# Transformer block: layer norm, causal attention, gated feed-forward, residual sum

A Trainium2 kernel in raw Bass, and a series of changes to it. Each change is traced through the code, then its result is given.

`fast_path` normalises `x`, projects it to queries, keys and values, runs causal softmax attention in `NU` score units (ten per group of heads), and adds the attention output and a gated feed-forward result to the residual in `res`. Each engine has its own program that walks the same unit index `n` up to `LAST`. PSUM banks 0 to 3 rotate over score units, 4 and 5 over gate and up products, and 6 and 7 over the remaining jobs through `job_bank`. Outside the feed-forward, operands are held as high and low fp16 parts, so that three fp16 products stand for one finer product, and probabilities reach `pt` through DMA transposes. Between the engine programs of `fast_path`, all order comes from named counting semaphores, which each program awaits through `Waits`; a flag computed at the end sends unsuitable inputs to `general_path`.

## The inputs

The reference program's inputs, by name, type and shape:

~~~text
L0_attn_x: float32 [16, 512, 512]
L0_attn_w_qkv: float32 [1536, 512]
L0_attn_b_qkv: float32 [1536]
L0_attn_w_out: float32 [512, 512]
L0_attn_b_out: float32 [512]
L0_ffn_gate_w: float32 [1408, 512]
L0_ffn_up_w: float32 [1408, 512]
L0_ffn_down_w: float32 [512, 1408]
L0_ffn_gate_s: float32 [1408]
L0_ffn_up_s: float32 [1408]
L0_ffn_down_s: float32 [512]
~~~

## The kernel

This version passes the check below. Parts that the changes do not touch are left out, as marked.

~~~python
from contextlib import ExitStack
import concourse.bass as bass
from concourse import mybir
ACT = mybir.ActivationFunctionType
ALU = mybir.AluOpType
AX = mybir.AxisListType
F32 = mybir.dt.float32
F16 = mybir.dt.float16
I32 = mybir.dt.int32
D = 512
S = 512
NG = 4
HPG = 4
INTER = 1408
NI = INTER // 128
EPS = 1e-5
XS = 2.0 ** 11
WS = 2.0 ** 13
QS = 2.0 ** 4
PS = 2.0 ** 15
HS = 2.0 ** 4
MASK = -1.0e30
U = 10
NSB = 4
NHT = 14
NSTAT = 8
class Waits:
    def __init__(self, eng):
        self.eng = eng
        self.seen = {}
    def wait_ge(self, sem, value):
        if value > self.seen.get(sem.name, 0):
            self.eng.wait_ge(sem, value)
            self.seen[sem.name] = value
def fused_block(nc, x, w_qkv, b_qkv, w_out, b_out, gate, up, down, gate_s, up_s, down_s, out):
    B = x.shape[0]
    args = (B, x, w_qkv, b_qkv, w_out, b_out, gate, up, down, gate_s, up_s, down_s, out)
    with ExitStack() as ctx:
        flag, stored = fast_path(nc, ctx, *args)
        general = nc.values_load(flag[0:1, 0:1], min_val=0, max_val=3)
        stored()
    with nc.If(general > 0), ExitStack() as ctx:
        general_path(nc, ctx, *args)
    nc.end_ifs()
def segs(u):
    p, k = divmod(u, 5)
    if k < 2:
        return [(2 * p + k, 3, 0)]
    if k < 4:
        return [(2 * p + k - 2, 2, 0), (2 * p + k - 2, 0, 384)]
    return [(2 * p, 1, 0), (2 * p + 1, 1, 256)]
def fast_path(nc, ctx, B, x, w_qkv, b_qkv, w_out, b_out, gate, up, down, gate_s, up_s, down_s, out):
    sb = lambda name, shape, dt: ctx.enter_context(nc.sbuf_tensor(name, shape, dt))
    sem = lambda name: ctx.enter_context(nc.semaphore(name))
    NGRP = 4 * B
    NU = U * NGRP
    NF = 2 * NI * B
# ... lines 58 to 67 left out
    def carve(n):
        parts[0] += n
        return small[:, parts[0] - n:parts[0]]
    bq, gsh, cis, half, ones = (carve(n) for n in (12, NI, NI, 1, 1))
    st_m, st_s, st_r, most, fl = (carve(n) for n in (2 * NSTAT, 2 * NSTAT, 2 * NSTAT, 20, 5))
    lst = [carve(9) for _ in range(4)]
    tests = carve(6 * NI)
# ... lines 75 to 78 left out
    vv = sb("vv", [128, 2, 4, 512], F16)
    q32 = [sb(f"q32_{i}", [128, 512], F32) for i in range(2)]
    qkp = [sb(f"qkp{i}", [128, 4, 512], F16) for i in range(2)]
    stk = [sb(f"stk{i}", [96, 4, 2, 512], F16) for i in range(2)]
    phl = [[sb(f"phl{i}", [128, 2, 2, 128 * (i + 1)], F16)] for i in range(3)]
    phl.append([sb(f"phl3_{p}", [128, 2, 2, 512], F16) for p in range(2)])
    pt = [sb(f"pt{i}", [128, 52, 128], F16) for i in range(2)]
    ft = [sb(f"ft{i}", [128, 256], F32) for i in range(3)]
    fh = [sb(f"fh{i}", [128, 256], F32) for i in range(3)]
    ht = sb("ht", [128, NHT, 2, 256], F16)
    x0 = [ht[:, NHT - 8 + 2 * t:NHT - 6 + 2 * t].rearrange("p a b c -> p (a b c)").bitcast(F32) for t in range(4)]
    att = sb("att", [128, 2, 4, 512], F16)
    res = [sb(f"res{i}", [128, 512], F32) for i in range(4)]
    dtmp = q32[0]
    xin = [sb(f"xin{i}", [128, 512], F32) for i in range(2)]
    xhl = [sb(f"xhl{i}", [128, 2, 512], F16) for i in range(2)]
    bank = [ctx.enter_context(nc.psum_tensor(f"bank{i}", [128, 512], F32)) for i in range(8)]
    s_s, s_qk, s_v, s_av, s_o, s_gu, s_dn, s_oe, s_flag = (sem("s_" + n) for n in ("s", "qk", "v", "av", "o", "gu", "dn", "oe", "flag"))
    a_exp, a_rec, a_hi, a_q32, a_vh, a_a32, a_ft, a_up, a_xh, a_w, a_wo, a_ms = (sem("a_" + n) for n in ("exp", "rec", "hi", "q32", "vh", "a32", "ft", "up", "xh", "w", "wo", "ms"))
    v_max, v_rc, v_lo, v_fa, v_fh, v_vl, v_oy, v_dd = (sem("v_" + n) for n in ("max", "rc", "lo", "fa", "fh", "vl", "oy", "dd"))
    v_bn, v_bna, v_var, v_xs, v_xl, v_w, v_wo, v_peak, v_most, v_chk, v_end = (
        sem("v_" + n) for n in ("bn", "bna", "var", "xs", "xl", "w", "wo", "peak", "most", "chk", "end"))
    p_qh, p_ql, p_ah, p_al, p_fm, p_hh, p_fl, p_res, p_dy = (sem("p_" + n) for n in ("qh", "ql", "ah", "al", "fm", "hh", "fl", "res", "dy"))
    p_rs, p_xh, p_w, p_ne, p_set = (sem("p_" + n) for n in ("rs", "xh", "w", "ne", "set"))
    d_small = [sem(f"d_small{i}") for i in range(5)]
    d_w = [sem(f"d_w{i}") for i in range(12)]
    d_ffn = [sem(f"d_ffn{i}") for i in range(15)]
    d_x0 = [sem(f"d_x0{i}") for i in range(4)]
    d_xin = [sem(f"d_xin{i}") for i in range(2)]
    d_xT = [sem(f"d_xT{i}") for i in range(4)]
    d_stk = [sem(f"d_stk{i}") for i in range(4)]
    d_pt = [[sem(f"d_pt{i}")] for i in range(3)] + [[sem(f"d_pt3_{p}") for p in range(2)]]
    d_res = [sem(f"d_res{i}") for i in range(4)]
    d_last = sem("d_last")
    d_y = [sem(f"d_y{i}") for i in range(4)]
    F_WIN = ((2, 2, 4, 5), (0, 2, 4, 5, 8), (0, 2, 4, 5, 7, 8), (0, 0, 2, 3, 4, 5, 8))
    F_FIRST = 1
    f_at = {}
    f = F_FIRST
    for n in range(NU):
        G, k = divmod(n, U)
        for where in (2, 4, 5, 7, 8, 9) if G == 0 else F_WIN[G % 4]:
            if k == where and f < NF:
                f_at[n] = f_at.get(n, ()) + (f,)
                f += 1
    assert f == NF
    AV_K, QK_K = 4, (3, 6)
    v_at, o_at, d_at = {}, {}, {}
    for b in range(B):
        if b == 0:
            v_at[0] = (0, 1, 0)
            v_at[1] = (0, 1, 1)
        else:
            v_at[40 * b] = (b, 0, 0)
            v_at[40 * b + 1] = (b, 0, 1)
            v_at[40 * b + 17] = (b, 1, 0)
            v_at[40 * b + 29] = (b, 1, 1)
        for t, k in enumerate((19, 21, 37, 39) if b < B - 1 else (19, 21, 40, 41)):
            d_at[40 * b + k] = (b, t)
        if b < B - 1:
            for t, k in enumerate((47, 48, 49, 51)):
                o_at[40 * b + k] = (b, t)
    av_at = {U * (G + 1) + AV_K: G for G in range(NGRP)}
    avs_ahead = {bt: sum(n < m for n in av_at) for m, bt in d_at.items()}
    ds_ahead = {G: sum(n < m for n in d_at) for m, G in av_at.items()}
    qk_at = {U * G + (1 if G % 4 == 3 and c == 0 else QK_K[c]): (G + 2, c) for G in range(NGRP - 2) for c in range(2)}
    norm_at = {}
    for b in range(1, B):
        for t in range(4):
            norm_at[40 * b - 40 + 4 * t + (3 if b == 1 else 0)] = (b, t)
    ffn_names = [(name, k) for k in range(NI) for name in ("wg", "wu", "wd")]
    check_at = {40 * (1 + c // 4) + (18, 22, 26, 30)[c % 4]: c for c in range(3 * NI)}
    peak_at = {80 + 12 * c: c for c in range(3 * NI)}
    wout_at = {(20, 24, 28, 32)[k]: k for k in range(4)}
    xin_load_at, xin_turn, xin_free, xin_reader = {}, {}, {}, [None, None]
    later = [(n - (4 if n < 4 else 3), ("norm", *v)) for n, v in norm_at.items()] + [(n - 3, ("check", c)) for n, c in check_at.items()]
    for n, what in sorted(later + [(n - 3, ("wout", k)) for n, k in wout_at.items()]):
        i = what[-1] % 2
# ... lines 157 to 164 left out
    LAST = NU + 6
# ... lines 166 to 169 left out
    def job(name, drain, value):
        j = len(drained)
        job_bank[name] = bank[6 + j % 2]
        job_free[name] = drained[j - 2] if j > 1 else None
        drained.append((drain, value))
# ... lines 175 to 199 left out
    NCH = len(chunks)
# ... lines 201 to 211 left out
    def xn_waits(w, b, tiles=(0, 1, 2, 3)):
        for t in tiles:
            w.wait_ge(d_xT[t], 16 * (b + 1))
    def tensor_program(eng):
        w = Waits(eng)
        mm = lambda o, lhs, rhs, start, stop, **k: eng.matmul(o, lhs, rhs, start=start, stop=stop, skip_group_check=True, **k)
        def scores(n):
            G, u = divmod(n, U)
            st, bk = stk[G % 2], bank[n % NSB]
            w.wait_ge(d_stk[2 * (G % 2) + u // 5], 96 * (G // 2 + 1))
            w.wait_ge(v_lo, n - NSB + 1)
            for j, qt, off in segs(u):
                W = 128 * (qt + 1)
                i = mm(bk[:, off:off + W], st[:, j, 0, 128 * qt:128 * qt + 128], st[:, j, 1, 0:W], True, True)
            i.then_inc(s_s, 1)
        def job_bank_free(name):
            if job_free[name]:
                w.wait_ge(*job_free[name])
            return job_bank[name]
        def qk(G, c):
            b, g = divmod(G, 4)
            m, xt = g + 4 * c, xnT[b % 2]
            w.wait_ge(*ready["wqkv", m])
            xn_waits(w, b)
            bk = job_bank_free(("qk", G, c))
            for kt in range(4):
                for wp, xp in ((0, 0), (0, 1), (1, 0)):
                    i = mm(bk[:, :], wqkv[:, wp, m, kt], xt[:, 4 * xp + kt], kt == 0 and not wp and not xp, kt == 3 and wp == 1)
            i.then_inc(s_qk, 1)
        def v(b, hf, tp):
            xt = xnT[b % 2]
            w.wait_ge(*ready["wqkv", 8 + 2 * hf])
            w.wait_ge(*ready["wqkv", 9 + 2 * hf])
            xn_waits(w, b, (2 * tp, 2 * tp + 1))
            bk = job_bank_free(("v", b, hf, tp))
            for tl in range(2):
                for kt in range(4):
                    for wp, xp in ((0, 0), (1, 0), (0, 1)):
                        i = mm(bk[:, 256 * tl:256 * tl + 256], xt[:, 4 * xp + kt, 128 * (2 * tp + tl):128 * (2 * tp + tl) + 128],
                               wqkv[:, wp, 8 + 2 * hf:10 + 2 * hf, kt], kt == 0 and not wp and not xp, kt == 3 and xp == 1)
            i.then_inc(s_v, 1)
        def av(G):
            b, g = divmod(G, 4)
            for qt in range(3):
                w.wait_ge(d_pt[qt][0], 16 * (2 * G + 2))
            for p in range(2):
                w.wait_ge(d_pt[3][p], 16 * (G + 1))
            w.wait_ge(v_vl, 4 * b + 2 * (g // 2) + 2)
            bk = job_bank_free(("av", G))
            for kt in range(4):
                for k, (vp, pp) in enumerate(((0, 0), (1, 0), (0, 1))):
                    for j in range(4):
                        step = 12 + 2 * (j % 2) + pp
                        a = step * kt + 2 * (j % 2) + pp + kt
                        i = mm(bk[32 * j:32 * j + 32, 128 * kt:512], vv[:, vp, kt, 128 * g + 32 * j:128 * g + 32 * j + 32],
                               pt[j // 2][:, a:a + step * (3 - kt) + 1:step, :], kt == 0 and k == 0, kt == 3 and k == 2,
                               tile_position=(0, 32 * j))
            i.then_inc(s_av, 1)
        def out_products(bk, t, lo, hi):
            prods = [(kt, ap, wp) for kt in range(4) for ap, wp in ((0, 0), (0, 1), (1, 0))]
            for kt, ap, wp in prods[lo:hi]:
                i = mm(bk[:, :], att[:, ap, kt, 128 * t:128 * t + 128], wout[:, wp, kt], kt == 0 and not ap and not wp, kt == 3 and ap == 1)
            return i
        def early_products(t, lo, hi):
            w.wait_ge(p_al, 4 * B - 2)
            if hi > 6:
                w.wait_ge(p_al, 4 * B - 1)
            if t < 2:
                w.wait_ge(v_fh, NF // 2)
                w.wait_ge(v_fa, NF)
            else:
                w.wait_ge(v_lo, NU - 5 + t)
            i = out_products(early_bank[t], t, lo, hi)
            if hi == 9:
                i.then_inc(s_oe, 1)
        def o(b, t):
            for k in range(4):
                w.wait_ge(*ready["wout", k])
            w.wait_ge(p_al, 4 * b + 4)
            bk = job_bank_free(("o", b, t))
            out_products(bk, t, 0, 12).then_inc(s_o, 1)
        def gate_up(f):
# ... lines 294 to 303 left out
            for z, wt in enumerate((wg, wu)):
                for kt in range(4):
                    for xp in range(2):
                        i = mm(bk[:, 256 * z:256 * z + 256], wt[:, k, kt], xt[:, 4 * xp + kt, 256 * hf:256 * hf + 256],
                               kt == 0 and xp == 0, kt == 3 and xp == 1)
            i.then_inc(s_gu, 1)
        def down_product(b, t):
            f0 = 22 * b + 11 * (t // 2)
            for k in range(NI):
                w.wait_ge(*ready["wd", k])
            w.wait_ge(p_fl, f0 + NI)
            bk = job_bank_free(("d", b, t))
            for k in range(NI):
                for pp in range(2):
                    i = mm(bk[:, :], ht[:, (f0 + k) % NHT, pp, 128 * (t % 2):128 * (t % 2) + 128], wd[:, k],
                           k == 0 and pp == 0, k == NI - 1 and pp == 1)
            i.then_inc(s_dn, 1)
        v(0, 0, 0)
# ... lines 322 to 328 left out
        for n in range(LAST):
            if n < NU:
                scores(n)
            for t, lo, hi in early_at.get(n, ()):
                early_products(t, lo, hi)
            if n in d_at:
                down_product(*d_at[n])
            if n in av_at:
                av(av_at[n])
            for t in early_behind_av.get(n, ()):
                early_products(t, 0, 9)
            if n in qk_at:
                qk(*qk_at[n])
            if n in v_at:
                v(*v_at[n])
            if n in o_at:
                o(*o_at[n])
            for f in f_at.get(n, ()):
                gate_up(f)
        w.wait_ge(v_chk, 1)
        w.wait_ge(v_lo, NU)
        eng.matmul(bank[3][0:1, 0:3], ones[:, :], flag_p[:, 0:3], start=True, stop=True).then_inc(s_flag, 1)
        w.wait_ge(s_oe, 4)
        w.wait_ge(p_al, 4 * B)
        for t in range(4):
            out_products(early_bank[t], t, 9, 12).then_inc(s_o, 1)
    def scalar_program(eng):
        w = Waits(eng)
        def weight(n):
            w.wait_ge(d_w[n], 16)
            eng.activation(flat(wqkv[:, 0, chunks[n]]), stage[n], ACT.Copy, scale=WS).then_inc(a_w, 1)
        def wout_high(k):
            w.wait_ge(d_xin[k % 2], 16 * xin_turn["wout", k])
            eng.activation(wout[:, 0, k], xin[k % 2][:, :], ACT.Copy, scale=WS).then_inc(a_wo, 1)
        def count_misses(c):
            w.wait_ge(p_ne, c + 1)
            eng.activation(xin[c % 2][:, :], xin[c % 2][:, :], ACT.Abs, accum_out=miss[:, c:c + 1]).then_inc(a_ms, 1)
        def tanh(f):
            k = f % NI
            w.wait_ge(p_set, 7)
            if f >= 3:
                w.wait_ge(*((p_fm, (f - 1) // 2) if f % 2 == 0 else (v_fh, (f - 1) // 2)))
            w.wait_ge(s_gu, f + 1)
            eng.activation(ft[f % 3][:, :], bank[4 + f % 2][:, 0:256], ACT.Tanh, scale=gsh[:, k:k + 1]).then_inc(a_ft, 1)
            if f % 2:
                w.wait_ge(p_set, 8)
                w.wait_ge(p_fl, f - 2)
                eng.activation(fh[f % 3][:, :], bank[4 + f % 2][:, 256:512], ACT.Copy, scale=cis[:, k:k + 1]).then_inc(a_up, 1)
        def drain_qk(G, c):
            m = G % 4 + 4 * c
            w.wait_ge(p_set, 7)
            w.wait_ge(p_ql, 2 * G + c)
            w.wait_ge(s_qk, 2 * G + c + 1)
            eng.activation(q32[1][:, :], job_bank["qk", G, c][:, :], ACT.Identity, bias=bq[:, m:m + 1],
                           scale=QS / (XS * WS)).then_inc(a_q32, 1)
        def drain_av(G):
            g = G % 4
            w.wait_ge(p_al, G)
            w.wait_ge(p_dy, ds_ahead[G])
            w.wait_ge(s_av, G + 1)
            eng.activation(q32[0][:, :], job_bank["av", G][:, :], ACT.Identity, bias=bq[:, 8 + g:9 + g], scale=1.0 / PS).then_inc(a_a32, 1)
        def v_high(b, hf, tp):
            psum = job_bank["v", b, hf, tp][:, :].rearrange("p (a f) -> p a f", a=2)
            if b:
                w.wait_ge(s_av, 4 * (b - 1) + 2 * hf + 2)
            w.wait_ge(s_v, 4 * b + 2 * hf + tp + 1)
            eng.activation(vv[:, 0, 2 * tp:2 * tp + 2, 256 * hf:256 * hf + 256], psum, ACT.Copy, scale=QS / (XS * WS)).then_inc(a_vh, 1)
        def high(n):
            G, u = divmod(n, U)
            pb = bank[n % NSB]
            if n < 2:
                w.wait_ge(d_xT[2], 16)
                w.wait_ge(d_xT[3], 16)
            for j, qt, off in segs(u):
                w.wait_ge(*((d_pt[3][j // 2], 16 * G) if qt == 3 else (d_pt[qt][0], 16 * (2 * G + j // 2))))
            if n % 2 == 0:
                c0 = 2 * (n % NSTAT)
                w.wait_ge(v_rc, n // 2 + 1)
                eng.activation(st_r[:, c0:c0 + 4], st_r[:, c0:c0 + 4], ACT.Copy, scale=PS).then_inc(a_rec, 1)
            w.wait_ge(a_rec, n // 2 + 1)
            for k, (j, qt, off) in enumerate(segs(u)):
                c, W = 2 * (n % NSTAT) + k, 128 * (qt + 1)
                i = eng.activation(part(qt, j)[:, j % 2, 0], pb[:, off:off + W], ACT.Copy, scale=st_r[:, c:c + 1])
            i.then_inc(a_hi, 1)
        def exponent(n):
            pb = bank[n % NSB]
            w.wait_ge(v_max, n + 1)
            for k, (j, qt, off) in enumerate(segs(n % U)):
                c, W = 2 * (n % NSTAT) + k, 128 * (qt + 1)
                i = eng.activation(pb[:, off:off + W], pb[:, off:off + W], ACT.Exp, bias=st_m[:, c:c + 1], scale=-1.0,
                                   accum_out=st_s[:, c:c + 1])
            i.then_inc(a_exp, 1)
        for t in range(4):
            hl = xhl[t][:, 0] if t < 2 else phl[3][0][:, t - 2, 0]
            w.wait_ge(v_xs, t + 1)
            eng.activation(hl, x0[t], ACT.Copy).then_inc(a_xh, 1)
            weight(t)
        for n in range(4, 7):
# ... lines 427 to 440 left out
        for n in range(LAST):
            for f in f_at.get(n - 1, ()):
                tanh(f)
            if n - 1 in qk_at:
                drain_qk(*qk_at[n - 1])
            if n - 1 in v_at:
                v_high(*v_at[n - 1])
            if n - 1 in av_at:
                drain_av(av_at[n - 1])
            if 2 <= n <= NU + 1:
                high(n - 2)
            if n < NU:
                exponent(n)
            if n - 1 in check_at:
                count_misses(check_at[n - 1])
            if n in wout_at:
                wout_high(wout_at[n])
    def vector_program(eng):
        w = Waits(eng)
        def weight_low(n):
            w.wait_ge(a_w, n + 1)
            m = chunks[n]
            eng.scalar_tensor_tensor(flat(wqkv[:, 1, m]), stage[n], WS, flat(wqkv[:, 0, m]), ALU.mult, ALU.subtract).then_inc(v_w, 1)
        def wout_low(k):
            w.wait_ge(a_wo, k + 1)
            eng.scalar_tensor_tensor(wout[:, 1, k], xin[k % 2][:, :], WS, wout[:, 0, k], ALU.mult, ALU.subtract).then_inc(v_wo, 1)
        def statistics(i, t, xi):
            st = lst[t]
            eng.bn_stats(st[:, 0:6], xi).then_inc(v_bn, 1)
            w.wait_ge(v_bn, i + 1)
            eng.bn_aggr(st[:, 6:8], st[:, 0:6]).then_inc(v_bna, 1)
            w.wait_ge(v_bna, i + 1)
            eng.tensor_scalar(st[:, 5:6], st[:, 7:8], EPS, 1.0 / (XS * XS), op0=ALU.add, op1=ALU.mult).then_inc(v_var, 1)
        def scaled(i, t, xi):
            st = lst[t]
            w.wait_ge(p_rs, i + 1)
            eng.tensor_scalar(xi, xi, st[:, 6:7], st[:, 8:9], op0=ALU.subtract, op1=ALU.mult).then_inc(v_xs, 1)
        def reciprocals(n):
            c0 = 2 * (n % NSTAT)
            if n == 0:
                w.wait_ge(p_set, 3)
            w.wait_ge(a_exp, n + 2)
            eng.reciprocal(st_r[:, c0:c0 + 4], st_s[:, c0:c0 + 4]).then_inc(v_rc, 1)
        def maximum(n):
            bk = bank[n % NSB]
            if n == 0:
                w.wait_ge(p_set, 2)
            w.wait_ge(s_s, n + 1)
            for k, (j, qt, off) in enumerate(segs(n % U)):
                c, W = 2 * (n % NSTAT) + k, 128 * (qt + 1)
                i = eng.tensor_tensor_reduce(
                    out=bk[:, off:off + W], in0=bk[:, off:off + W], in1=mask[:, 512 - W:512],
                    scale=-(32.0 ** -0.5) / (QS * QS), scalar=3.0e38, op0=ALU.add, op1=ALU.min, accum_out=st_m[:, c:c + 1])
            i.then_inc(v_max, 1)
        def low(n):
            pb = bank[n % NSB]
            w.wait_ge(a_hi, n + 1)
            for k, (j, qt, off) in enumerate(segs(n % U)):
                c, W = 2 * (n % NSTAT) + k, 128 * (qt + 1)
                i = eng.scalar_tensor_tensor(part(qt, j)[:, j % 2, 1], pb[:, off:off + W], st_r[:, c:c + 1], part(qt, j)[:, j % 2, 0],
                                             ALU.mult, ALU.subtract)
            i.then_inc(v_lo, 1)
        def hidden(f):
            k = f % NI
            tt, hh, bk = ft[f % 3], fh[f % 3], bank[4 + f % 2]
            w.wait_ge(a_ft, f + 1)
            if f % 2:
                w.wait_ge(a_up, f // 2 + 1)
            eng.scalar_tensor_tensor(tt[:, :], tt[:, :], 1.0, bk[:, 0:256], ALU.add, ALU.mult).then_inc(v_fa, 1)
            if f % 2 == 0:
                w.wait_ge(p_set, 8)
                w.wait_ge(p_fl, f - 2)
                w.wait_ge(v_fa, f + 1)
                eng.scalar_tensor_tensor(hh[:, :], bk[:, 256:512], cis[:, k:k + 1], tt[:, :], ALU.mult, ALU.mult).then_inc(v_fh, 1)
        def v_low(b, hf, tp):
            psum = job_bank["v", b, hf, tp][:, :].rearrange("p (a f) -> p a f", a=2)
            half_of = lambda p: vv[:, p, 2 * tp:2 * tp + 2, 256 * hf:256 * hf + 256]
            w.wait_ge(a_vh, 4 * b + 2 * hf + tp + 1)
            eng.scalar_tensor_tensor(half_of(1), psum, QS / (XS * WS), half_of(0), ALU.mult, ALU.subtract).then_inc(v_vl, 1)
        def out_add(b, t):
            bk = job_bank["o", b, t] if b < B - 1 else early_bank[t]
            w.wait_ge(p_dy, 4 * b + t + 1)
            w.wait_ge(s_o, 4 * b + t + 1)
            eng.scalar_tensor_tensor(res[t][:, :], bk[:, :], 1.0 / (QS * WS), res[t][:, :], ALU.mult, ALU.add).then_inc(v_oy, 1)
        def down_scale(b, t):
            w.wait_ge(p_set, 9)
            w.wait_ge(p_dy, 4 * b + t)
            w.wait_ge(p_al, avs_ahead[b, t])
            w.wait_ge(s_dn, 4 * b + t + 1)
            eng.tensor_tensor(dtmp[:, :], job_bank["d", b, t][:, :], dsc[:, :], ALU.mult).then_inc(v_dd, 1)
        def check_most(i):
            if i < 16:
                src = flat(wqkv[:, 0, i]) if i < 12 else wout[:, 0, i - 12]
                w.wait_ge(*ready[("wqkv", i) if i < 12 else ("wout", i - 12)])
            else:
                src = (bq[:, :], cis[:, :], dsc[:, :])[i - 16]
            eng.tensor_reduce(most[:, i:i + 1], src, AX.X, ALU.max, apply_absolute_value=True).then_inc(v_most, 1)
        def check_peak(c):
            name, k = ffn_names[c]
            w.wait_ge(*ready[name, k])
            src = {"wg": flat(wg[:, k]), "wu": flat(wu[:, k]), "wd": wd[:, k]}[name]
            eng.tensor_reduce(peak[:, c:c + 1], src, AX.X, ALU.max, apply_absolute_value=True).then_inc(v_peak, 1)
        def check_end():
            col = lambda a, b=None: most[:, a:(b or a + 1)]
            w.wait_ge(v_xs, 4 * B)
            w.wait_ge(v_most, 19)
            w.wait_ge(v_peak, 3 * NI)
            eng.tensor_reduce(flag_p[:, 1:2], col(8, 12), AX.X, ALU.max)
            eng.tensor_reduce(flag_p[:, 2:3], col(12, 16), AX.X, ALU.max).then_inc(v_end, 1)
            w.wait_ge(v_end, 1)
            eng.tensor_scalar(flag_p[:, 1:3], flag_p[:, 1:3], WS / 1024, None, op0=ALU.is_ge)
            w.wait_ge(a_ms, 3 * NI)
            eng.tensor_scalar(miss[:, :], miss[:, :], 0.0, None, op0=ALU.not_equal)
            eng.tensor_scalar(peak[:, :], peak[:, :], 1.0, None, op0=ALU.is_gt)
            eng.tensor_scalar(col(0, 16), col(0, 16), 4.0 * WS, None, op0=ALU.is_gt)
            eng.tensor_scalar(col(16), col(16), 1024 * QS, None, op0=ALU.is_gt)
            eng.tensor_scalar(col(17), col(17), 0.5 * 65504 / (XS * XS * D * D), None, op0=ALU.is_gt)
            eng.tensor_scalar(col(18), col(18), 1.0 / HS, None, op0=ALU.is_gt).then_inc(v_end, 1)
            w.wait_ge(v_end, 2)
            eng.tensor_reduce(col(19), col(0, 19), AX.X, ALU.add)
            eng.tensor_reduce(flag_p[:, 0:1], tests[:, :], AX.X, ALU.add).then_inc(v_end, 1)
            w.wait_ge(v_end, 3)
            eng.tensor_tensor(flag_p[:, 0:1], flag_p[:, 0:1], col(19), ALU.add).then_inc(v_chk, 1)
        def check_flag():
            w.wait_ge(s_flag, 1)
            eng.tensor_scalar(flag[:, 0:1], bank[3][0:1, 0:1], 0.5, None, op0=ALU.is_gt)
            eng.tensor_scalar(flag[:, 1:3], bank[3][0:1, 1:3], 0.5, None, op0=ALU.is_lt).then_inc(v_end, 1)
            w.wait_ge(v_end, 4)
            eng.tensor_reduce(flag[:, 3:4], flag[:, 0:3], AX.X, ALU.add).then_inc(v_end, 1)
            w.wait_ge(v_end, 5)
            eng.tensor_copy(flag_i[:, :], flag[:, 3:4]).then_inc(v_end, 1)
        def first_statistics(t):
            w.wait_ge(d_x0[t], 16)
            statistics(t, t, x0[t])
        def first_scaled(t):
            w.wait_ge(p_rs, t + 1)
            eng.tensor_scalar(x0[t], x0[t], lst[t][:, 6:7], lst[t][:, 8:9], op0=ALU.subtract, op1=ALU.mult).then_inc(v_xs, 1)
        def first_low(t):
            hl = xhl[t][:, :, :] if t < 2 else phl[3][0][:, t - 2]
            w.wait_ge(a_xh, t + 1)
            eng.tensor_tensor(hl[:, 1], x0[t], hl[:, 0], ALU.subtract).then_inc(v_xl, 1)
        first_statistics(0)
        first_statistics(1)
# ... lines 584 to 591 left out
        weight_low(0)
        first_low(2)
        weight_low(1)
        first_low(3)
        for n in range(2, 7):
            weight_low(n)
        v_low(0, 0, 0)
        for n in range(7, 10):
            weight_low(n)
        v_low(0, 0, 1)
        for n in range(10, 12):
            weight_low(n)
        for f in range(F_FIRST):
            hidden(f)
        for n in range(LAST):
            if n % 2 == 0 and 2 <= n <= NU:
                reciprocals(n - 2)
            if n < NU:
                maximum(n)
            if n <= NU and n - 1 in d_at:
                down_scale(*d_at[n - 1])
            for f in f_at.get(n - 1, ()):
                hidden(f)
            if 2 <= n <= NU + 1:
                low(n - 2)
            if n > NU and n - 1 in d_at:
                down_scale(*d_at[n - 1])
            if n - 1 in v_at:
                v_low(*v_at[n - 1])
            if n - 1 in o_at:
                out_add(*o_at[n - 1])
            if n in norm_at:
                b, t = norm_at[n]
                w.wait_ge(d_xin[t % 2], 16 * xin_turn["norm", b, t])
                statistics(4 * b + t, t, xin[t % 2][:, :])
            if n - 4 in norm_at:
                b, t = norm_at[n - 4]
                hl = xhl[t % 2]
                w.wait_ge(p_xh, 4 * b + t - 3)
                w.wait_ge(v_xs, 4 * b + t + 1)
                eng.tensor_tensor(hl[:, 1], xin[t % 2][:, :], hl[:, 0], ALU.subtract).then_inc(v_xl, 1)
            if n - 2 in norm_at:
                b, t = norm_at[n - 2]
                scaled(4 * b + t, t, xin[t % 2][:, :])
            if n - 1 in wout_at:
                wout_low(wout_at[n - 1])
            if n in peak_at:
                check_peak(peak_at[n])
            if 0 <= n - 40 * (B - 1) < 19:
                check_most(n - 40 * (B - 1))
            if n == NU + 2:
                check_end()
        check_flag()
        for t in range(4):
            out_add(B - 1, t)
    def gpsimd_program(eng):
        w = Waits(eng)
        def load_ffn(i):
            name, lo, hi = ffn_loads[i]
            if name == "wd":
                dst = wd[:, lo:hi]
            else:
                dst = {"wg": wg, "wu": wu}[name][:, lo:hi].rearrange("p k a b -> p k (a b)")
            eng.dma_start(dst, {"wg": gate, "wu": up, "wd": down}[name][lo:hi].rearrange("k p f -> p k f")).then_inc(d_ffn[i], 16)
        def compare(c):
            name, k = ffn_names[c]
            w16 = {"wg": flat(wg[:, k]), "wu": flat(wu[:, k]), "wd": wd[:, k]}[name]
            w.wait_ge(*ready[name, k])
            w.wait_ge(d_xin[c % 2], 16 * xin_turn["check", c])
            eng.tensor_tensor(xin[c % 2][:, :], xin[c % 2][:, :], w16, ALU.subtract).then_inc(p_ne, 1)
        def split_qk(G, c):
            kp, s = qkp[G % 2], q32[1]
            hi, lo = ((1, 0), (2, 3))[c]
            i = 2 * G + c + 1
            for p in range(2):
                w.wait_ge(d_stk[2 * (G % 2) + p], 96 * (G // 2))
            w.wait_ge(a_q32, i)
            eng.tensor_scalar(kp[:, hi], s[:, :], 1.0, 1.0, op0=ALU.mult, op1=ALU.mult).then_inc(p_qh, 1)
            w.wait_ge(p_qh, i)
            eng.tensor_tensor(kp[:, lo], s[:, :], kp[:, hi], ALU.subtract).then_inc(p_ql, 1)
        def split_av(G):
            b, g = divmod(G, 4)
            w.wait_ge(s_o, 4 * b)
            if G == 0:
                w.wait_ge(v_w, 8)
            w.wait_ge(a_a32, G + 1)
            eng.tensor_scalar(att[:, 0, g], q32[0][:, :], 1.0, 1.0, op0=ALU.mult, op1=ALU.mult).then_inc(p_ah, 1)
            w.wait_ge(p_ah, G + 1)
            eng.tensor_tensor(att[:, 1, g], q32[0][:, :], att[:, 0, g], ALU.subtract).then_inc(p_al, 1)
        def split_hidden(f):
            hs, hh = ht[:, f % NHT], fh[f % 3]
# ... lines 683 to 686 left out
            if f % 2:
                w.wait_ge(a_up, f // 2 + 1)
                w.wait_ge(v_fa, f + 1)
                eng.tensor_tensor(hh[:, :], hh[:, :], ft[f % 3][:, :], ALU.mult).then_inc(p_fm, 1)
                w.wait_ge(p_fm, f // 2 + 1)
            else:
                w.wait_ge(v_fh, f // 2 + 1)
            eng.tensor_scalar(hs[:, 0], hh[:, :], 1.0, 1.0, op0=ALU.mult, op1=ALU.mult).then_inc(p_hh, 1)
            w.wait_ge(p_hh, f + 1)
            eng.tensor_tensor(hs[:, 1], hh[:, :], hs[:, 0], ALU.subtract).then_inc(p_fl, 1)
        def residual(b, t):
            w.wait_ge(d_small[4], 16)
            w.wait_ge(d_res[t], 16 * (b + 1))
            eng.tensor_tensor(res[t][:, :], res[t][:, :], bout[:, :], ALU.add).then_inc(p_res, 1)
        def down_add(b, t):
            w.wait_ge(p_res, 4 * b + t + 1)
            w.wait_ge(v_dd, 4 * b + t + 1)
            eng.tensor_tensor(res[t][:, :], res[t][:, :], dtmp[:, :], ALU.add).then_inc(p_dy, 1)
        def root(i, t):
            st = lst[t]
            w.wait_ge(v_var, i + 1)
            eng.tensor_tensor(st[:, 8:9], st[:, 5:6], half[:, :], ALU.pow).then_inc(p_rs, 1)
        def load_xin(what):
            i = what[-1] % 2
            if xin_free[what]:
                w.wait_ge(*xin_free[what])
            if what[0] == "norm":
                src = x[what[1], 128 * what[2]:128 * what[2] + 128, :]
            elif what[0] == "wout":
                src = w_out[what[1]]
            else:
                name, k = ffn_names[what[1]]
                src = {"wg": gate, "wu": up, "wd": down}[name][k]
            eng.dma_start(xin[i][:, :], src).then_inc(d_xin[i], 16)
        def store_y(b, t):
            w.wait_ge(v_oy, 4 * b + t + 1)
            eng.dma_start(out[b, 128 * t:128 * t + 128, :], res[t][:, :]).then_inc(d_y[t], 16)
        def load_res(b, t):
            if b:
                w.wait_ge(d_y[t], 16 * b)
            else:
                w.wait_ge(v_w, t + 1)
            eng.dma_start(res[t][:, :], x[b, 128 * t:128 * t + 128, :]).then_inc(d_res[t], 16)
# ... lines 730 to 732 left out
        eng.affine_select(out=mask[:, 384:512], in_=mask[:, 384:512], compare_op=ALU.is_ge, fill=MASK, base=0,
                          pattern=[[-1, 128]], channel_multiplier=1).then_inc(p_set, 1)
        eng.memset(st_s[:, :], 1.0)
        eng.memset(half[:, :], -0.5).then_inc(p_set, 1)
        w.wait_ge(p_set, 3)
        for t in range(4):
            root(t, t)
        w.wait_ge(d_small[0], 16)
        eng.tensor_scalar(bq[:, :], bq[:, :], QS, 1.0, op0=ALU.mult, op1=ALU.mult).then_inc(p_set, 1)
        w.wait_ge(d_small[1], 16)
        w.wait_ge(d_small[2], 16)
        eng.tensor_tensor(cis[:, :], gsh[:, :], cis[:, :], ALU.mult).then_inc(p_set, 1)
        w.wait_ge(p_set, 5)
        eng.tensor_scalar(gsh[:, :], gsh[:, :], 0.5 / XS, 1.0, op0=ALU.mult, op1=ALU.mult).then_inc(p_set, 2)
        eng.tensor_scalar(cis[:, :], cis[:, :], 0.5 * HS / (XS * XS), 1.0, op0=ALU.mult, op1=ALU.mult).then_inc(p_set, 1)
        w.wait_ge(d_xT[3], 16)
        for i in range(6):
# ... lines 750 to 754 left out
        split_qk(1, 0)
        split_qk(1, 1)
        for i in range(8, 12):
            load_ffn(i)
        w.wait_ge(d_small[3], 16)
        eng.tensor_scalar(dsc[:, :], dsc[:, :], 1.0 / HS, 1.0, op0=ALU.mult, op1=ALU.mult).then_inc(p_set, 1)
        load_xin(xin_load_at[-1])
        for f in range(F_FIRST):
            split_hidden(f)
        for n in range(LAST):
            if n - 1 in norm_at:
                b, t = norm_at[n - 1]
                root(4 * b + t, t)
            if n - 1 in qk_at:
                split_qk(*qk_at[n - 1])
            if n - 1 in av_at:
                split_av(av_at[n - 1])
            if n - 4 in res_at:
                residual(*res_at[n - 4])
            if n - 1 in d_at:
                down_add(*d_at[n - 1])
            for f in f_at.get(n - 1, ()):
                split_hidden(f)
            if n in check_at:
                compare(check_at[n])
            if n - 3 in norm_at:
                b, t = norm_at[n - 3]
                i = 4 * b + t
                if t >= 2:
                    w.wait_ge(d_xT[t - 2], 16 * (b + 1))
                elif b >= 2:
                    w.wait_ge(d_xT[t + 2], 16 * b)
                else:
                    w.wait_ge(d_xT[t], 16)
                w.wait_ge(v_xs, i + 1)
                eng.tensor_scalar(xhl[t % 2][:, 0], xin[t % 2][:, :], 1.0, 1.0, op0=ALU.mult, op1=ALU.mult).then_inc(p_xh, 1)
            for i in ffn_load_at.get(n, ()):
                load_ffn(i)
# ... lines 793 to 798 left out
    def sync_program(eng):
        w = Waits(eng)
        def load_weight(n):
            eng.dma_start(stage[n], w_qkv[chunks[n]]).then_inc(d_w[n], 16)
        def turn_x(b, t, hl):
            w.wait_ge(v_xl, 4 * b + t + 1)
            if b == 1:
                w.wait_ge(v_w, NCH)
            if b >= 2:
                w.wait_ge(s_gu, 22 * (b - 1))
                w.wait_ge(s_v, 4 * (b - 1))
                w.wait_ge(s_qk, 8 * (b - 1))
            eng.dma_start_transpose(xnT[b % 2][:, :, 128 * t:128 * t + 128], flat(hl)).then_inc(d_xT[t], 16)
        def stack(G, p, blks):
            w.wait_ge(s_s, U * (G - 2) + 5 * p + 5)
            w.wait_ge(p_ql, 2 * G + 2)
            for blk in blks:
                a, step = ((1, 1), (1, 2), (0, 2))[blk]
                for j in (2 * p, 2 * p + 1):
                    eng.dma_start(stk[G % 2][32 * blk:32 * blk + 32, j],
                                  qkp[G % 2][32 * j:32 * j + 32, a:a + step + 1:step, :]).then_inc(d_stk[2 * (G % 2) + p], 16)
        def turn_p(G, p, qt, n):
            nb = 4 * (qt + 1)
            w.wait_ge(s_av, G)
            w.wait_ge(v_lo, n + 1)
            eng.dma_start_transpose(pt[p][:, 12 * qt:12 * qt + nb, :],
                                    part(qt, 2 * p)[:, :, :, :].rearrange("p a b c -> p (a b c)")).then_inc(d_pt[qt][p if qt == 3 else 0], 16)
        for t in range(4):
            eng.dma_start(x0[t], x[0, 128 * t:128 * t + 128, :]).then_inc(d_x0[t], 16)
# ... lines 828 to 874 left out
    def stored():
        for t in range(4):
            nc.sync.wait_ge(d_y[t], 16 * (B - 1))
        nc.sync.wait_ge(d_last, 64)
    return flag_i, stored
def general_path(nc, ctx, B, x, w_qkv, b_qkv, w_out, b_out, gate, up, down, gate_s, up_s, down_s, out):
    sb = lambda name, shape, dt=F32: ctx.enter_context(nc.sbuf_tensor("g_" + name, shape, dt))
    pe, dve, act, pool, sp = nc.tensor, nc.vector, nc.scalar, nc.gpsimd, nc.sync
    loads = ctx.enter_context(nc.semaphore("g_loads"))
# ... lines 884 to 908 left out
    ps = [ctx.enter_context(nc.psum_tensor(f"g_ps{i}", [128, 512], F32)) for i in range(8)]
    loaded = [0]
    def load(dst, src):
        sp.dma_start(dst, src).then_inc(loads, 16)
        loaded[0] += 16
    def step():
        if loaded[0]:
            sp.wait_ge(loads, loaded[0])
            loaded[0] = 0
            nc.all_engine_barrier()
            sp.sem_clear(loads)
        nc.all_engine_barrier()
    def product(o, pairs):
        for n, (w, m) in enumerate(pairs):
            pe.matmul(o, w, m, start=n == 0, stop=n == len(pairs) - 1)
# ... lines 924 to 1052 left out
_INS = ["L0_attn_x", "L0_attn_w_qkv", "L0_attn_b_qkv", "L0_attn_w_out", "L0_attn_b_out", "L0_ffn_gate_w",
        "L0_ffn_up_w", "L0_ffn_down_w", "L0_ffn_gate_s", "L0_ffn_up_s", "L0_ffn_down_s"]
def kernel(**inputs):
# ... lines 1056 to 1077 left out
    for name, v in laid.items():
        v = _np.ascontiguousarray(v)
        arrays[f"in_{name}_dram"] = v
        args.append(nc.dram_tensor(f"in_{name}_dram", v.shape, _mybir.dt.from_np(v.dtype), kind="ExternalInput").ap())
    args.append(nc.dram_tensor("out_0_dram", a["L0_attn_x"].shape, _mybir.dt.from_np(_np.dtype("float32")), kind="ExternalOutput").ap())
# ... lines 1083 to 1086 left out
~~~

## The check

Each version is built for the chip and then run in the instruction-level simulator with its race detector on. The run must end, and the outputs must be finite and agree with the reference within bounds. A version can fail by a data race (a PSUM bank conflict among them), a semaphore race, a deadlock, NaN or inf, wrong values, a read of memory that it has not written, or a refusal by the build. The simulator fills memory that was never written with NaN and refuses most reads of bytes that still belong to an earlier tile.

## Change 1, to the kernel above

~~~diff
--- before.py
+++ after.py
@@ -110,6 +110,7 @@
     d_pt = [[sem(f"d_pt{i}")] for i in range(3)] + [[sem(f"d_pt3_{p}") for p in range(2)]]
     d_res = [sem(f"d_res{i}") for i in range(4)]
     d_last = sem("d_last")
+    v_ah, v_al = (sem("v_" + n) for n in ("ah", "al"))
     d_y = [sem(f"d_y{i}") for i in range(4)]
     F_WIN = ((2, 2, 4, 5), (0, 2, 4, 5, 8), (0, 2, 4, 5, 7, 8), (0, 0, 2, 3, 4, 5, 8))
     F_FIRST = 1
@@ -349,7 +350,7 @@
         w.wait_ge(v_lo, NU)
         eng.matmul(bank[3][0:1, 0:3], ones[:, :], flag_p[:, 0:3], start=True, stop=True).then_inc(s_flag, 1)
         w.wait_ge(s_oe, 4)
-        w.wait_ge(p_al, 4 * B)
+        w.wait_ge(v_al, 1)
         for t in range(4):
             out_products(early_bank[t], t, 9, 12).then_inc(s_o, 1)
     def scalar_program(eng):
@@ -401,11 +402,12 @@
                 w.wait_ge(d_xT[3], 16)
             for j, qt, off in segs(u):
                 w.wait_ge(*((d_pt[3][j // 2], 16 * G) if qt == 3 else (d_pt[qt][0], 16 * (2 * G + j // 2))))
-            if n % 2 == 0:
-                c0 = 2 * (n % NSTAT)
-                w.wait_ge(v_rc, n // 2 + 1)
-                eng.activation(st_r[:, c0:c0 + 4], st_r[:, c0:c0 + 4], ACT.Copy, scale=PS).then_inc(a_rec, 1)
-            w.wait_ge(a_rec, n // 2 + 1)
+            pair, c0 = n // 2 + n // (NU - 1), 2 * (n % NSTAT)
+            if n % 2 == 0 or n == NU - 1:
+                c1 = c0 + (4 if n < NU - 2 else 2)
+                w.wait_ge(v_rc, pair + 1)
+                eng.activation(st_r[:, c0:c1], st_r[:, c0:c1], ACT.Copy, scale=PS).then_inc(a_rec, 1)
+            w.wait_ge(a_rec, pair + 1)
             for k, (j, qt, off) in enumerate(segs(u)):
                 c, W = 2 * (n % NSTAT) + k, 128 * (qt + 1)
                 i = eng.activation(part(qt, j)[:, j % 2, 0], pb[:, off:off + W], ACT.Copy, scale=st_r[:, c:c + 1])
@@ -475,12 +477,12 @@
             st = lst[t]
             w.wait_ge(p_rs, i + 1)
             eng.tensor_scalar(xi, xi, st[:, 6:7], st[:, 8:9], op0=ALU.subtract, op1=ALU.mult).then_inc(v_xs, 1)
-        def reciprocals(n):
+        def reciprocals(n, units=2):
             c0 = 2 * (n % NSTAT)
             if n == 0:
                 w.wait_ge(p_set, 3)
-            w.wait_ge(a_exp, n + 2)
-            eng.reciprocal(st_r[:, c0:c0 + 4], st_s[:, c0:c0 + 4]).then_inc(v_rc, 1)
+            w.wait_ge(a_exp, n + units)
+            eng.reciprocal(st_r[:, c0:c0 + 2 * units], st_s[:, c0:c0 + 2 * units]).then_inc(v_rc, 1)
         def maximum(n):
             bk = bank[n % NSB]
             if n == 0:
@@ -522,6 +524,11 @@
             w.wait_ge(p_dy, 4 * b + t + 1)
             w.wait_ge(s_o, 4 * b + t + 1)
             eng.scalar_tensor_tensor(res[t][:, :], bk[:, :], 1.0 / (QS * WS), res[t][:, :], ALU.mult, ALU.add).then_inc(v_oy, 1)
+        def split_last_av():
+            w.wait_ge(a_a32, NGRP)
+            eng.tensor_scalar(att[:, 0, 3], q32[0][:, :], 1.0, 1.0, op0=ALU.mult, op1=ALU.mult).then_inc(v_ah, 1)
+            w.wait_ge(v_ah, 1)
+            eng.tensor_tensor(att[:, 1, 3], q32[0][:, :], att[:, 0, 3], ALU.subtract).then_inc(v_al, 1)
         def down_scale(b, t):
             w.wait_ge(p_set, 9)
             w.wait_ge(p_dy, 4 * b + t)
@@ -604,8 +611,11 @@
         for f in range(F_FIRST):
             hidden(f)
         for n in range(LAST):
-            if n % 2 == 0 and 2 <= n <= NU:
+            if n % 2 == 0 and 2 <= n < NU:
                 reciprocals(n - 2)
+            if n == NU:
+                reciprocals(NU - 2, 1)
+                reciprocals(NU - 1, 1)
             if n < NU:
                 maximum(n)
             if n <= NU and n - 1 in d_at:
@@ -641,6 +651,7 @@
                 check_most(n - 40 * (B - 1))
             if n == NU + 2:
                 check_end()
+        split_last_av()
         check_flag()
         for t in range(4):
             out_add(B - 1, t)
@@ -767,7 +778,7 @@
                 root(4 * b + t, t)
             if n - 1 in qk_at:
                 split_qk(*qk_at[n - 1])
-            if n - 1 in av_at:
+            if n - 1 in av_at and av_at[n - 1] < NGRP - 1:
                 split_av(av_at[n - 1])
             if n - 4 in res_at:
                 residual(*res_at[n - 4])
~~~

The last group's split into `att` moves from `gpsimd_program` to `split_last_av` on the vector engine, and the last two units get separate reciprocals and `st_r` scalings. Two things are to be checked: whether the `v_rc` and `a_rec` counts reached through `pair` match the `st_r` columns each unit reads, and whether every reader of the last `att` slices waits on `v_al`, with no wait needing `p_al` at `4 * B`.

The calls `reciprocals(0)` to `reciprocals(NU - 4)` raise `v_rc` to NU/2 − 1; at `n == NU` the two single-unit calls raise it to NU/2 and NU/2 + 1. NU is a multiple of 8, so they write `st_r` columns 12:14 and 14:16. In `high`, `pair` is NU/2 − 1 for unit `NU - 2` and NU/2 for unit `NU - 1`, so each awaits its own call's count and scales exactly its own two columns. `a_rec` takes the same values. Earlier units have `pair` equal to `n // 2` and keep four columns.

`split_last_av` writes `att[:, 0, 3]`, awaits `v_ah`, writes `att[:, 1, 3]` and raises `v_al`, so `v_al >= 1` covers both writes. The slices are free by then: the `out_add` calls of batch B − 2 in the vector loop have awaited `s_o` at 4(B − 1), which covers every earlier read, and `a_a32 >= NGRP` stands behind `p_al >= NGRP - 1`, which covers every GpSimd write. The products of `kt` 3 are entries 9 to 11, and for the last batch only the final `out_products` calls take them, behind `v_al`. `p_al` now ends at 4B − 1. `early_products` and `drain_av` need at most that, `down_scale` needs `avs_ahead`, at most NGRP − 1, and `o` needs at most 4B − 4. Every wait is met.

Verdict: it passes the check.

Result: the version passed the check.

## Change 2, on top of change 1

~~~diff
--- before.py
+++ after.py
@@ -778,7 +778,7 @@
                 root(4 * b + t, t)
             if n - 1 in qk_at:
                 split_qk(*qk_at[n - 1])
-            if n - 1 in av_at and av_at[n - 1] < NGRP - 1:
+            if n - 1 in av_at:
                 split_av(av_at[n - 1])
             if n - 4 in res_at:
                 residual(*res_at[n - 4])
~~~

The condition that kept `gpsimd_program` from calling `split_av` for the last group is removed, while `split_last_av` stays in `vector_program`. Two things are to be checked: whether all writes and reads of `att[:, 0, 3]` and `att[:, 1, 3]` by the two engines are ordered by semaphores, and whether the last `out_products` calls wait for every writer of those slices.

`split_av(NGRP - 1)` on GpSimd writes `att[:, 0, 3]` and then `att[:, 1, 3]`, behind `w.wait_ge(a_a32, G + 1)`, which is NGRP. `split_last_av` on the vector engine writes the same two slices behind `w.wait_ge(a_a32, NGRP)`. One instruction, in `drain_av(NGRP - 1)`, brings `a_a32` to NGRP and releases both. `split_av` names neither `v_ah` nor `v_al`. The vector engine awaits `p_al` only up to `avs_ahead`, NGRP − 1 for the last `d_at` entry, one short of the new split's increment. The two writes of `att[:, 0, 3]` therefore have no order, and the vector subtraction can read that slice while GpSimd rewrites it.

The last `out_products` calls await `w.wait_ge(v_al, 1)`, which covers the vector writes alone. GpSimd's writes lift `p_al` to 4B, and the largest `p_al` wait in `tensor_program` is `4 * B - 1`, so the products can read the slices during GpSimd's write. That is a second fault. The clash of writes is met first, because both first writes are released by `a_a32`, before `v_al` can release the products.

Verdict: it fails with a data race.

Result: the version failed with a data race.

~~~text
RaceCondition: Single-core race (core 0)
WRITE(att) without proper synchronization with prior op WRITE(att) which is DVE instruction #4510, but this WRITE is only synchronized with DVE instructions through #4497.
Prior Instruction I-23671 : DVE TensorScalarPtr wait:S[a_a32]>=64 out=[dt.float16@att_set+1536:[[4096, 128], [1, 512]]] in=[dt.float32@q32_0_set:[[512, 128], [1, 512]], 1, 1] op0=AluOpType.mult reverse0=False op1=AluOpType.mult reverse1=False apply_transpose=False is_tensor_scalar_addr=False is_scalar_tensor_tensor=False is_tensor_tensor_scan=False negate_second_output=False  update:S[v_ah]++1
[cut]
~~~

## Change 3, on top of change 1

~~~diff
--- before.py
+++ after.py
@@ -110,7 +110,7 @@
     d_pt = [[sem(f"d_pt{i}")] for i in range(3)] + [[sem(f"d_pt3_{p}") for p in range(2)]]
     d_res = [sem(f"d_res{i}") for i in range(4)]
     d_last = sem("d_last")
-    v_ah, v_al = (sem("v_" + n) for n in ("ah", "al"))
+    a_last, v_last, v_al = (sem(n) for n in ("a_last", "v_last", "v_al"))
     d_y = [sem(f"d_y{i}") for i in range(4)]
     F_WIN = ((2, 2, 4, 5), (0, 2, 4, 5, 8), (0, 2, 4, 5, 7, 8), (0, 0, 2, 3, 4, 5, 8))
     F_FIRST = 1
@@ -350,6 +350,7 @@
         w.wait_ge(v_lo, NU)
         eng.matmul(bank[3][0:1, 0:3], ones[:, :], flag_p[:, 0:3], start=True, stop=True).then_inc(s_flag, 1)
         w.wait_ge(s_oe, 4)
+        w.wait_ge(a_last, 1)
         w.wait_ge(v_al, 1)
         for t in range(4):
             out_products(early_bank[t], t, 9, 12).then_inc(s_o, 1)
@@ -384,6 +385,10 @@
                            scale=QS / (XS * WS)).then_inc(a_q32, 1)
         def drain_av(G):
             g = G % 4
+            if G == NGRP - 1:
+                w.wait_ge(s_av, G + 1)
+                eng.activation(att[:, 0, g], job_bank["av", G][:, :], ACT.Identity, bias=bq[:, 8 + g:9 + g], scale=1.0 / PS).then_inc(a_last, 1)
+                return
             w.wait_ge(p_al, G)
             w.wait_ge(p_dy, ds_ahead[G])
             w.wait_ge(s_av, G + 1)
@@ -524,10 +529,13 @@
             w.wait_ge(p_dy, 4 * b + t + 1)
             w.wait_ge(s_o, 4 * b + t + 1)
             eng.scalar_tensor_tensor(res[t][:, :], bk[:, :], 1.0 / (QS * WS), res[t][:, :], ALU.mult, ALU.add).then_inc(v_oy, 1)
-        def split_last_av():
-            w.wait_ge(a_a32, NGRP)
-            eng.tensor_scalar(att[:, 0, 3], q32[0][:, :], 1.0, 1.0, op0=ALU.mult, op1=ALU.mult).then_inc(v_ah, 1)
-            w.wait_ge(v_ah, 1)
+        def last_av():
+            w.wait_ge(p_al, NGRP - 1)
+            w.wait_ge(p_dy, 4 * B)
+            w.wait_ge(s_av, NGRP)
+            eng.tensor_scalar(q32[0][:, :], job_bank["av", NGRP - 1][:, :], 1.0 / PS, bq[:, 11:12], op0=ALU.mult, op1=ALU.add).then_inc(v_last, 1)
+            w.wait_ge(v_last, 1)
+            w.wait_ge(a_last, 1)
             eng.tensor_tensor(att[:, 1, 3], q32[0][:, :], att[:, 0, 3], ALU.subtract).then_inc(v_al, 1)
         def down_scale(b, t):
             w.wait_ge(p_set, 9)
@@ -651,7 +659,7 @@
                 check_most(n - 40 * (B - 1))
             if n == NU + 2:
                 check_end()
-        split_last_av()
+        last_av()
         check_flag()
         for t in range(4):
             out_add(B - 1, t)
~~~

For the last group, `drain_av` writes `att[:, 0, 3]` straight from PSUM, and `last_av` computes `q32[0]` from the same bank on the vector engine. Two things are to be checked: whether the scalar and vector reads of `job_bank["av", NGRP - 1]` may run without an order between them, and whether `att[:, 0, 3]` and `q32[0]` are free when written under the waits that remain.

In the new branch `drain_av(NGRP - 1)` awaits `s_av >= NGRP` and reads all of `job_bank["av", G]` on the scalar engine. `last_av` awaits `p_al`, `p_dy` and the same `s_av` value, then reads all of that bank with `tensor_scalar`. The bank is `[128, 512]` F32, 2 KiB on every partition, so both reads touch all four quadrants. The scalar engine never awaits `v_last`, and `w.wait_ge(a_last, 1)` in `last_av` stands after the vector read. No line orders the reads. The Trainium skill (PSUM — Partial Sum Buffer) makes two engines on one bank and quadrant a collision, reads against reads included, with wrong data for the readers. The version breaks here.

`att[:, 0, 3]` is free when written: `drain_av(NGRP - 2)` awaited `p_al >= NGRP - 2`, and the split of group `NGRP - 4` inside that count awaited `s_o` at 4(B − 1), every earlier use. `q32[0]` is free too, since `p_al >= NGRP - 1` and `p_dy >= 4 * B` cover all its GpSimd readers.

Verdict: it fails with a data race.

Result: the version failed with a data race.

~~~text
PsumBankConflict: PSUM bank conflict (core 0): Activation READ(bank7) and the earlier DVE READ(bank7) both use PSUM bank 7, partitions 0-31, and nothing orders them: the earlier instruction is DVE instruction #4510 and engine Activation is only synchronized with DVE instructions through #4496. Two engines may not access one 2048-byte PSUM bank within the same 32-partition quadrant at the same time, reads included and whether or not their bytes overlap (here partitions 0-127 on DVE and 0-127 on Activation): the bank is one single-ported RAM per partition and the hardware does not arbitrate. On trn2 the NEFF runs to completion and NRT reports TRAINIUM_NC_ERROR_TYPE_PSUM_COLLISION (NRT_EXEC_COMPLETED_WITH_ERR, code 1004), a colliding read can return corrupted data and a colliding Activation or DVE write is mostly dropped; measured for every pairing of a PE write, an Activation read or write and a DVE read or write in one block, clean across quadrants and across banks. Order the two with a semaphore wait, or put them on different banks. (neuron-cc's scheduler fences such pairs, in a pass concourse does not run; Tile serializes the accesses to each PSUM bank.)
[cut]
~~~

## Change 4, on top of change 1

~~~diff
--- before.py
+++ after.py
@@ -350,7 +350,7 @@
         w.wait_ge(v_lo, NU)
         eng.matmul(bank[3][0:1, 0:3], ones[:, :], flag_p[:, 0:3], start=True, stop=True).then_inc(s_flag, 1)
         w.wait_ge(s_oe, 4)
-        w.wait_ge(v_al, 1)
+        w.wait_ge(p_al, 4 * B)
         for t in range(4):
             out_products(early_bank[t], t, 9, 12).then_inc(s_o, 1)
     def scalar_program(eng):
@@ -402,12 +402,11 @@
                 w.wait_ge(d_xT[3], 16)
             for j, qt, off in segs(u):
                 w.wait_ge(*((d_pt[3][j // 2], 16 * G) if qt == 3 else (d_pt[qt][0], 16 * (2 * G + j // 2))))
-            pair, c0 = n // 2 + n // (NU - 1), 2 * (n % NSTAT)
-            if n % 2 == 0 or n == NU - 1:
-                c1 = c0 + (4 if n < NU - 2 else 2)
-                w.wait_ge(v_rc, pair + 1)
-                eng.activation(st_r[:, c0:c1], st_r[:, c0:c1], ACT.Copy, scale=PS).then_inc(a_rec, 1)
-            w.wait_ge(a_rec, pair + 1)
+            if n % 2 == 0:
+                c0 = 2 * (n % NSTAT)
+                w.wait_ge(v_rc, n // 2 + 1)
+                eng.activation(st_r[:, c0:c0 + 4], st_r[:, c0:c0 + 4], ACT.Copy, scale=PS).then_inc(a_rec, 1)
+            w.wait_ge(a_rec, n // 2 + 1)
             for k, (j, qt, off) in enumerate(segs(u)):
                 c, W = 2 * (n % NSTAT) + k, 128 * (qt + 1)
                 i = eng.activation(part(qt, j)[:, j % 2, 0], pb[:, off:off + W], ACT.Copy, scale=st_r[:, c:c + 1])
~~~

The final tensor wait returns to `p_al` at `4 * B`, and `high` returns to one scaling of four `st_r` columns per pair, while `split_last_av` and the single-unit reciprocals stay. Two things are to be checked: whether `p_al` reaches `4 * B` with the increments that remain, and whether the `v_rc` wait in `high(NU - 2)` covers both reciprocals whose columns it scales.

`p_al` is raised once per `split_av` call, and `gpsimd_program` still skips the call for group `NGRP - 1`, so it ends at 4B − 1. `split_last_av` raises `v_al`, which nothing awaits now. `w.wait_ge(p_al, 4 * B)` can never pass: the tensor engine parks there, the last four `s_o` increments never come, and `out_add(B - 1, 0)` parks the vector engine as well.

`reciprocals(0)` to `reciprocals(NU - 4)` raise `v_rc` to NU/2 − 1, `reciprocals(NU - 2, 1)` to NU/2, and `reciprocals(NU - 1, 1)` to NU/2 + 1. `high(NU - 2)` awaits `n // 2 + 1`, which is NU/2, and scales `st_r` columns 12:16. Columns 14:16 are written by the second call, whose increment it does not await. The scalar read and rewrite of those columns races with the vector write, and unit `NU - 1` can be left without the factor `PS`.

The race is met first: the final tensor wait stands behind `w.wait_ge(v_lo, NU)`, and `low` reaches that count only after `high(NU - 2)` has run.

Verdict: it fails with a data race.

Result: the version failed with a data race.

~~~text
RaceCondition: Single-core race (core 0)
READ(small) without proper synchronization with prior op WRITE(small) which is DVE instruction #4491, but this READ is only synchronized with DVE instructions through #4490.
Prior Instruction I-23638 : DVE Reciprocal wait:S[a_exp]>=640 out=[dt.float32@small_set+82:[[211, 128], [1, 2]]] in=[dt.float32@small_set+66:[[211, 128], [1, 2]]]  update:S[v_rc]++1
Current Instruction I-30084 : ACT Activation wait:S[v_rc]>=320 out=[dt.float32@small_set+80:[[211, 128], [1, 4]]] in=[dt.float32@small_set+80:[[211, 128], [1, 4]], 0, 32768, 0] func=ActivationFunctionType.Copy  update:S[a_rec]++1
~~~

## Change 5, on top of change 1

~~~diff
--- before.py
+++ after.py
@@ -110,7 +110,7 @@
     d_pt = [[sem(f"d_pt{i}")] for i in range(3)] + [[sem(f"d_pt3_{p}") for p in range(2)]]
     d_res = [sem(f"d_res{i}") for i in range(4)]
     d_last = sem("d_last")
-    v_ah, v_al = (sem("v_" + n) for n in ("ah", "al"))
+    a_last, v_last, v_al = (sem(n) for n in ("a_last", "v_last", "v_al"))
     d_y = [sem(f"d_y{i}") for i in range(4)]
     F_WIN = ((2, 2, 4, 5), (0, 2, 4, 5, 8), (0, 2, 4, 5, 7, 8), (0, 0, 2, 3, 4, 5, 8))
     F_FIRST = 1
@@ -350,6 +350,7 @@
         w.wait_ge(v_lo, NU)
         eng.matmul(bank[3][0:1, 0:3], ones[:, :], flag_p[:, 0:3], start=True, stop=True).then_inc(s_flag, 1)
         w.wait_ge(s_oe, 4)
+        w.wait_ge(a_last, 1)
         w.wait_ge(v_al, 1)
         for t in range(4):
             out_products(early_bank[t], t, 9, 12).then_inc(s_o, 1)
@@ -524,10 +525,13 @@
             w.wait_ge(p_dy, 4 * b + t + 1)
             w.wait_ge(s_o, 4 * b + t + 1)
             eng.scalar_tensor_tensor(res[t][:, :], bk[:, :], 1.0 / (QS * WS), res[t][:, :], ALU.mult, ALU.add).then_inc(v_oy, 1)
-        def split_last_av():
-            w.wait_ge(a_a32, NGRP)
-            eng.tensor_scalar(att[:, 0, 3], q32[0][:, :], 1.0, 1.0, op0=ALU.mult, op1=ALU.mult).then_inc(v_ah, 1)
-            w.wait_ge(v_ah, 1)
+        def last_av():
+            w.wait_ge(p_al, NGRP - 1)
+            w.wait_ge(p_dy, 4 * B)
+            w.wait_ge(s_av, NGRP)
+            eng.tensor_scalar(q32[0][:, :], job_bank["av", NGRP - 1][:, :], 1.0 / PS, bq[:, 11:12], op0=ALU.mult, op1=ALU.add).then_inc(v_last, 1)
+            w.wait_ge(v_last, 1)
+            w.wait_ge(a_last, 1)
             eng.tensor_tensor(att[:, 1, 3], q32[0][:, :], att[:, 0, 3], ALU.subtract).then_inc(v_al, 1)
         def down_scale(b, t):
             w.wait_ge(p_set, 9)
@@ -651,7 +655,7 @@
                 check_most(n - 40 * (B - 1))
             if n == NU + 2:
                 check_end()
-        split_last_av()
+        last_av()
         check_flag()
         for t in range(4):
             out_add(B - 1, t)
~~~

The function `last_av` replaces `split_last_av`, computing `q32[0]` from PSUM on the vector engine, and waits on `a_last` are added in `last_av` and `tensor_program`, with `drain_av` left as it was. Two things are to be checked: whether some instruction increments `a_last` after writing `att[:, 0, 3]`, and whether the writes of `q32[0]` by `drain_av(NGRP - 1)` and `last_av` are ordered.

`a_last` appears where it is created and in two waits, in `last_av` and in `tensor_program`. No `then_inc` names it, and no instruction writes `att[:, 0, 3]` for the last group now that `split_last_av` is gone. Both waits for 1 would park their engines for good.

`drain_av(NGRP - 1)` is unchanged: it awaits `p_al >= NGRP - 1`, `p_dy >= 4 * B` (from `ds_ahead`) and `s_av >= NGRP`, then reads all of `job_bank["av", G]` into `q32[0]`. The first instruction of `last_av` awaits the same three counts, reads the same whole bank and also writes `q32[0]`. `drain_av` does not await `v_last`, and `last_av` does not await `a_a32`, so neither the reads nor the writes have an order. The Trainium skill (PSUM — Partial Sum Buffer) makes two engines on one bank and quadrant a collision, even for two reads, so the version breaks on that bank.

This clash is met before the deadlock: the vector read stands ahead of `w.wait_ge(a_last, 1)`, and the scalar read awaits nothing from it.

Verdict: it fails with a data race.

Result: the version failed with a data race.

~~~text
PsumBankConflict: PSUM bank conflict (core 0): Activation READ(bank7) and the earlier DVE READ(bank7) both use PSUM bank 7, partitions 0-31, and nothing orders them: the earlier instruction is DVE instruction #4510 and engine Activation is only synchronized with DVE instructions through #4497. Two engines may not access one 2048-byte PSUM bank within the same 32-partition quadrant at the same time, reads included and whether or not their bytes overlap (here partitions 0-127 on DVE and 0-127 on Activation): the bank is one single-ported RAM per partition and the hardware does not arbitrate. On trn2 the NEFF runs to completion and NRT reports TRAINIUM_NC_ERROR_TYPE_PSUM_COLLISION (NRT_EXEC_COMPLETED_WITH_ERR, code 1004), a colliding read can return corrupted data and a colliding Activation or DVE write is mostly dropped; measured for every pairing of a PE write, an Activation read or write and a DVE read or write in one block, clean across quadrants and across banks. Order the two with a semaphore wait, or put them on different banks. (neuron-cc's scheduler fences such pairs, in a pass concourse does not run; Tile serializes the accesses to each PSUM bank.)
[cut]
~~~
